# A change to a kernel

A Trainium2 kernel in raw Bass. Each change is traced through the code before it is run; then its result is given, and at the end why.

## The inputs

From the reference program:

~~~python
kernel_name = 'mk_xattn_seq_d4_seqx_r2_28bf42'
~~~

The reference program's inputs, by name, type and shape:

~~~text
x: float32 [4, 1024, 512]
ctx_2048: float32 [4, 64, 1024]
mask_S_fk1: float32 [1024]
mask_S_fk0: float32 [1024]
L0_xattn_wq: float32 [512, 512]
L0_xattn_wk: float32 [1024, 128]
L0_xattn_wv: float32 [1024, 128]
L0_xattn_wo: float32 [512, 512]
L0_xattn_norm_w: float32 [512]
L1_xattn_Wq: float32 [512, 1024]
L1_xattn_Wk: float32 [1024, 1024]
L1_xattn_Wv: float32 [1024, 1024]
L1_xattn_Wo: float32 [1024, 512]
L1_xattn_bo: float32 [512]
L1_xattn_token_indices_A: int32 [2]
L1_xattn_token_indices_B: int32 [2]
L2_xattn_wq: float32 [512, 512]
L2_xattn_wk: float32 [1024, 128]
L2_xattn_wv: float32 [1024, 128]
L2_xattn_wo: float32 [512, 512]
L2_xattn_norm_w: float32 [512]
L3_xattn_Wq: float32 [512, 1024]
L3_xattn_Wk: float32 [1024, 1024]
L3_xattn_Wv: float32 [1024, 1024]
L3_xattn_Wo: float32 [1024, 512]
L3_xattn_bo: float32 [512]
L3_xattn_token_indices_A: int32 [2]
L3_xattn_token_indices_B: int32 [2]
~~~

## The kernel

This version passes the check below. Parts that the changes do not touch are left out, as marked.

~~~python
from contextlib import ExitStack
import numpy as np
import concourse.bass as bass
from concourse import mybir
F32 = mybir.dt.float32
F32R = mybir.dt.float32r
I32 = mybir.dt.int32
ALU = mybir.AluOpType
ACT = mybir.ActivationFunctionType
AX_X = mybir.AxisListType.X
P = 128
BATCH = 4
TOKENS = 1024
D = 512
DC = D // P
KEYS = 64
CTX = 1024
CC = CTX // P
HEADS = 16
KVH = 4
HD_G = D // HEADS
HK = HEADS * KEYS
KC = HK // P
BLK = 512
NBLK = TOKENS // BLK
TT = BLK // P
HALF = 512
HH = HALF // KEYS
STEPS = 8
PAIRS = 2
ITS = PAIRS * BATCH
G_SCALE = float(np.float32(1.0) / np.sqrt(np.float32(HD_G)))
M_SCALE = 0.125
SUPPRESS = 20.0
EPS = 1e-5
AUX = TT * NBLK * KEYS + DC
def bass_cross_attention_stack(nc, xT, ctxT, wkvM, wkvG, wqG, woG, wqM, woM, normw, bo, masks, idx, xs):
    ctx = ExitStack()
    with ctx:
        def sb(name, shape, dt=F32):
            return ctx.enter_context(nc.sbuf_tensor(name, shape, dt))
        def sem(name):
            return ctx.enter_context(nc.semaphore(name))
        sFM = nc.dram_tensor("s_fm", (PAIRS, KC, DC, P, BATCH, P), F32, kind="Internal").ap()
        sFN = nc.dram_tensor("s_fn", (PAIRS, KC, BATCH // 2, 2, P, D), F32, kind="Internal").ap()
        sKG = nc.dram_tensor("s_kg", (PAIRS, BATCH, 2, P, KEYS), F32, kind="Internal").ap()
        sVG = nc.dram_tensor("s_vg", (PAIRS, BATCH, KEYS, P), F32, kind="Internal").ap()
        sAux = nc.dram_tensor("s_aux", (PAIRS, P, AUX), F32, kind="Internal").ap()
        foldM = sb("foldM", [P, 2, DC, HK], F32R)
        foldN = sb("foldN", [P, 2, KC, D], F32R)
        qT = foldM[:, :, :, HALF:HK]
        oT = foldN[:, :, KC - 2:KC, :]
        X = [sb(f"x{b}", [P, DC, BLK]) for b in range(NBLK)]
        xhl = sb("xhl", [P, 2, DC, BLK], F32R)
        xqhl = sb("xqhl", [P, 2, 2, BLK], F32R)
        xsq = sb("xsq", [P, 2, BLK])
        sqsum = sb("sqsum", [P, BLK])
        prob = [sb(f"prob{b}", [P, TT, HK]) for b in range(2)]
        pT = sb("pT", [P, 2, 2, BLK], F32R)
        pF = sb("pF", [P, 2, BLK])
        kG = sb("kG", [P, 2, HK], F32R)
        vG = sb("vG", [P, KC, P])
        wqo = sb("wqo", [P, 2, DC, D], F32R)
        wraw = sb("wraw", [P, DC, D])
        ring = sb("ring", [P, 4, BLK])
        spare = sb("spare", [P, BLK])
        aux = sb("aux", [P, AUX])
        ident = sb("ident", [P, P])
# ... lines 69 to 78 left out
        bias = aux[:, 0:TT * NBLK * KEYS].rearrange("p (t k) -> p t k", k=KEYS)
        bout = aux[:, TT * NBLK * KEYS:AUX]
        def bank(name):
            return ctx.enter_context(nc.psum_tensor(name, [P, 512], F32))
        OB = [bank(f"OB{c}") for c in range(4)]
        TB = bank("TB")
        MX = bank("MX")
        SB = [bank(f"SB{i}") for i in range(2)]
        FB = [OB[2], OB[3], TB, MX]
        names = ("ctx_in cx_hi cx_lo w_hi w_lo made taken g_hi kv_hi f_hi f_lo folded ev_a ev_d "
                 "ld_w ws_scaled ws_hi ws_lo c_in c_norm "
                 "c_made c_f c_eq c_m1 c_m2 c_m3 c_both c_sel c_scale bias_a bias_b aux_st zero idented ld_vg "
                 "ld_kg ld_x0 ld_x1 ld_aux stored0 stored1 scores copied biased maxed evac "
                 "exped hsummed summed normed trans prodd pt_hi pt_lo mixed ot_hi ot_lo outd xnew xb_hi xb_lo_p xb_lo_d "
                 "qchunk qd q_hi q_lo x_hi x_lo x_sq rmsd sq_added powd invd fold_hi fa_lo fb_lo").split()
        S = {n: sem("s_" + n) for n in names}
        w_in = [sem(f"s_w_in{i}") for i in range(4)]
        f_in = [sem(f"s_f_in{i}") for i in range(4)]
        f_st = [sem(f"s_f_st{i}") for i in range(2)]
        wg_in = [sem(f"s_wg_in{i}") for i in range(2)]
        g_st = [sem(f"s_g_st{i}") for i in range(PAIRS)]
        ld_ring = [sem(f"s_ld_ring{i}") for i in range(4)]
        block = ctx.enter_context(nc.Block())
        cx = prob[0][:, 0:2, :].rearrange("p a (b n) -> p (a b) n", n=BATCH * KEYS)
        w32 = [prob[1][:, s, :].rearrange("p (c m) -> p c m", c=CC) for s in range(4)]
        wG = X[0][:, :, :].rearrange("p a n -> p (a n)").rearrange("p (s c m) -> p s c m", s=2, c=CC)
        cxhl = xhl[:, :, :, :].rearrange("p s a (b n) -> p s (a b) n", n=BATCH * KEYS)
        flatN = foldN[:, :, :, :].rearrange("p s c n -> p (s c n)")
        whl = [flatN[:, i * 2048:(i + 1) * 2048].rearrange("p (s c m) -> p s c m", s=2, c=CC) for i in range(4)]
        f32 = [X[1][:, i, :] for i in range(4)]
        fhl = [pT[:, i, :, :] for i in range(2)]
        kv = [foldM[:, :, i, 0:BATCH * KEYS] for i in range(2)]
        stK = [xqhl[:, lp, 0, :].rearrange("p (s n) -> p s n", s=2) for lp in range(PAIRS)]
        stV = [pF[:, lp, 0:2 * P].rearrange("p (h n) -> p h n", h=2) for lp in range(PAIRS)]
        kG4 = kG[:, :, :].rearrange("p s (j n) -> p s j n", j=KVH)
        cst = sqsum[:, 0:64]
        idxi = small[:, 56:64].bitcast(I32)
        GROUP = 3
        MASKED = 2 * PAIRS * KC
        AFTER = 3
        EARLY = MASKED - STEPS
        ALL = PAIRS * GROUP + MASKED
        def g_step(lp, i):
            return i if lp == 0 else GROUP + (AFTER + i + 1) + i
        def m_step(n):
            return GROUP + n + min(max(n - AFTER, 0), GROUP)
        def staged(n):
            if n % 2 == 0:
                return ring if n < 8 else X[0]
            if n < EARLY:
                return prob[0][:, 2:4, :].rearrange("p a (o n) -> p (a o) n", n=BLK)
            return wraw
        def own(n, i, r):
            if n // KC % 2 == 0:
                flat = staged(n)[:, 2 * i:2 * i + 2, :].rearrange("p o (b h k) -> p (o b) h k", b=BATCH, h=2)
                return flat[:, :, r, :], FB[2 * i + r][:, :].rearrange("p (ob k) -> p ob k", k=KEYS)
            return staged(n)[:, 2 * i + r, :], FB[2 * i + r][:, :]
        def t_bank(ph, t):
            return MX if ph in (0, 3) and t % 2 else TB
        def fold_part(i, part):
            if i < 8:
                return foldM[:, part, i % 4, (i // 4) * HALF:(i // 4 + 1) * HALF]
            return foldN[:, part, i - 8, :]
        @block.sync
        def _(sp):
            sp.dma_start(cx, ctxT).then_inc(S["ctx_in"], 16)
            for n in range(2):
                sp.dma_start(wG[:, n], wkvG[0, n]).then_inc(wg_in[n], 16)
            def w_load(n):
                if n >= 4:
                    sp.wait_ge(S["w_lo"], n - 3)
                sp.dma_start(w32[n % 4], wkvM[n]).then_inc(w_in[n % 4], 16)
            def f_load(n):
                if n >= 4:
                    sp.wait_ge(S["f_lo"], n - 3)
                src = (wqM if n // KC % 2 == 0 else woM)[n // (2 * KC), n % KC]
                sp.dma_start(f32[n % 4], src).then_inc(f_in[n % 4], 16)
            def f_store(n):
                lp, t = n // (2 * KC), n % KC
                for i in range(2):
                    sp.wait_ge(S["ev_a"], 2 * n + i + 1)
                    sp.wait_ge(S["ev_d"], 2 * n + i + 1)
                    if n // KC % 2 == 0:
                        dst = sFM[lp, t, 2 * i:2 * i + 2].rearrange("o p b n -> p o (b n)")
                    else:
                        dst = sFN[lp, t, i].rearrange("r p d -> p r d")
                    sp.dma_start(dst, staged(n)[:, 2 * i:2 * i + 2, :]).then_inc(f_st[n % 2], 16)
            def g_store(lp, i):
                sp.wait_ge(S["taken"], g_step(lp, i) + 1)
                if i == 0:
                    for b in range(BATCH):
                        sp.dma_start(sKG[lp, b].rearrange("s p k -> p s k"),
                                     stK[lp][:, :, b * KEYS:(b + 1) * KEYS].bitcast(F32)).then_inc(g_st[lp], 16)
                else:
                    sp.dma_start(sVG[lp, 2 * (i - 1):2 * i].rearrange("b k n -> (b k) n"),
                                 stV[lp][:, i - 1]).then_inc(g_st[lp], 16)
            def kg_load(it):
                for r in range(4):
                    sp.dma_start(kG4[32 * r:32 * r + 32, :, :, KEYS * r:KEYS * (r + 1)].bitcast(F32),
                                 sKG.rearrange("l b s (j d) k -> (l b) d s j k", d=HD_G)[it]).then_inc(S["ld_kg"], 16)
            def vg_load(it):
                for a in range(2):
                    for odd in range(2):
                        col = HD_G * (2 * odd + a)
                        sp.dma_start(vG[64 * a:64 * a + 64, odd::2, col:col + HD_G],
                                     sVG.rearrange("l b k (g d) -> (l b) k g d", d=HD_G)[it]).then_inc(S["ld_vg"], 16)
            for n in range(4):
                w_load(n)
                if n < 2:
# ... lines 188 to 191 left out
            sp.dma_start(cst[:, 0:16], masks).then_inc(S["c_in"], 16)
            sp.dma_start(cst[:, 24:32], bo).then_inc(S["c_in"], 16)
            for n in range(4, MASKED + 9):
                if n < MASKED:
                    w_load(n)
                if n == 5:
                    for i in range(GROUP):
                        g_store(0, i)
                    for i in range(2):
                        sp.dma_start(wG[:, i], wkvG[1, i]).then_inc(wg_in[i], 16)
                    f_load(2)
                    f_load(3)
                if 0 <= n - 12 < GROUP:
                    g_store(1, n - 12)
                if n >= 9:
                    f_store(n - 9)
                if 4 <= n - 3 < MASKED:
                    f_load(n - 3)
                if n == 11:
                    sp.dma_start(wraw[:, :, :], wqG[0]).then_inc(S["ld_w"], 16)
                if n == 19:
                    sp.wait_ge(S["zero"], 2)
                    for i in range(PAIRS):
                        sp.wait_ge(g_st[i], (BATCH + 2) * 16)
                    kg_load(0)
                if n == 21:
                    vg_load(0)
                if n == 20:
                    sp.wait_ge(f_st[0], 4 * 32)
                if 20 <= n < 20 + DC:
                    sp.dma_start(ring[:, n - 20, :], xT[0, 0, :, n - 20, :]).then_inc(ld_ring[n - 20], 16)
                if n == MASKED:
                    for c in range(DC):
                        sp.wait_ge(S["x_lo"], c + 1)
                        sp.wait_ge(S["x_sq"], c + 1)
                        sp.dma_start(ring[:, c, :], xT[0, 1, :, c, :]).then_inc(ld_ring[c], 16)
            sp.wait_ge(f_st[1], 16 * 32)
            sp.wait_ge(S["ws_lo"], DC)
            sp.dma_start(wraw[:, :, :], woG[0]).then_inc(S["ld_w"], 16)
            sp.wait_ge(f_st[0], 16 * 32)
            sp.dma_start(X[0][:, :, :], xT[0, 0]).then_inc(S["ld_x0"], 16)
            def body(it, lp, first, last):
                b = it - BATCH * lp
                nxt = (it + 1) // BATCH
                def x_of(blk):
                    return xs[it, blk] if lp else xT[it, blk]
                def ring_load(slot, src, *waits):
                    for name, count in waits:
                        sp.wait_ge(S[name], count)
                    sp.dma_start(ring[:, slot, :], src).then_inc(ld_ring[slot], 16)
                def half(hf, c):
                    return sFM[lp, 4 * hf:4 * hf + 4, c, :, b, :].rearrange("t p n -> p t n")
                def half_load(hf, c, *waits):
                    for name, count in waits:
                        sp.wait_ge(S[name], count)
                    sp.dma_start(ring[:, c, :].rearrange("p (t n) -> p t n", t=4), half(hf, c)).then_inc(ld_ring[c], 16)
                if not first:
                    sp.wait_ge(S["scores"], 32 * it - 16)
                    kg_load(it)
                    for c in range(DC):
                        ring_load(c, x_of(0)[:, c, :], ("fb_lo", 12 * it + c - 3))
                    vg_load(it)
                    sp.wait_ge(S["ws_lo"], 8 * it + 4)
                    sp.dma_start(wraw[:, :, :], woG[lp]).then_inc(S["ld_w"], 16)
                    for c in range(DC):
                        half_load(0, c, ("x_lo", 8 * it + c + 1), ("x_sq", 8 * it + c + 1))
                    sp.wait_ge(S["stored0"], 16 * it)
                    sp.dma_start(X[0][:, :, :], x_of(0)).then_inc(S["ld_x0"], 16)
                    for c in range(DC):
                        ring_load(c, x_of(1)[:, c, :], ("fa_lo", 4 * it + c + 1))
                else:
                    for c in range(DC):
                        half_load(0, c, ("x_lo", c + 5), ("x_sq", c + 5))
                if first:
                    sp.wait_ge(S["aux_st"], 2 * 16)
                else:
                    sp.wait_ge(S["xnew"], 16 * it)
                sp.dma_start(aux[:, :], sAux[lp]).then_inc(S["ld_aux"], 16)
                if not first:
                    sp.wait_ge(S["stored1"], 16 * it)
                sp.dma_start(X[1][:, :, :], x_of(1)).then_inc(S["ld_x1"], 16)
                for c in range(DC):
                    if first:
                        half_load(1, c, ("fa_lo", c + 1))
                    else:
                        half_load(1, c, ("x_lo", 8 * it + c + 5), ("x_sq", 8 * it + c + 5))
                if not last:
                    sp.wait_ge(S["ws_lo"], 8 * it + 8)
                    sp.dma_start(wraw[:, :, :], wqG[nxt]).then_inc(S["ld_w"], 16)
                for t in range(KC):
                    sp.wait_ge(S["fb_lo"], 12 * it + t + 1)
                    for r in range(2):
                        sp.dma_start(ring[64 * r:64 * r + 64, t % 4, :],
                                     sFN[lp, t, b // 2, r, 64 * (b % 2):64 * (b % 2) + 64, :]).then_inc(ld_ring[t % 4], 16)
            for it in range(ITS):
                body(it, it // BATCH, it == 0, it == ITS - 1)
            sp.wait_ge(S["stored0"], 16 * ITS)
            sp.wait_ge(S["stored1"], 16 * (ITS - 1 + DC))
        @block.tensor
        def _(pe):
            def three(out, a_hi, a_lo, b_hi, b_lo, start, stop):
                pe.matmul(out, a_hi, b_hi, start=start, stop=False)
                pe.matmul(out, a_hi, b_lo, start=False, stop=False)
                return pe.matmul(out, a_lo, b_hi, start=False, stop=stop)
            pe.wait_ge(S["ctx_in"], 16)
            def g_made(lp, i):
                step = g_step(lp, i)
                if step >= 2:
                    pe.wait_ge(S["taken"], step - 1)
                if i < 2:
                    pe.wait_ge(wg_in[i], 16 * (lp + 1))
                for c in range(CC):
                    if i == 0:
                        last = pe.matmul(OB[step % 2][:, 0:BATCH * KEYS], wG[:, 0, c, :], cx[:, c, :],
                                         start=(c == 0), stop=(c == CC - 1))
                    else:
                        last = pe.matmul(OB[step % 2][:, 0:P], cx[:, c, (i - 1) * P:i * P], wG[:, 1, c, :],
                                         start=(c == 0), stop=(c == CC - 1))
                last.then_inc(S["made"], 1)
            def m_made(n):
                step = m_step(n)
                pe.wait_ge(S["taken"], step - 1)
                if n == 0:
                    pe.wait_ge(S["cx_lo"], 2)
                if n == EARLY:
                    pe.wait_ge(S["q_lo"], 4)
                pe.wait_ge(S["w_lo"], n + 1)
                for c in range(CC):
                    last = three(OB[step % 2][:, 0:BATCH * KEYS], whl[n % 4][:, 0, c, :], whl[n % 4][:, 1, c, :],
                                 cxhl[:, 0, c, :], cxhl[:, 1, c, :], c == 0, c == CC - 1)
                last.then_inc(S["made"], 1)
            def folding(n):
                pe.wait_ge(S["taken"], m_step(n) + 1)
                pe.wait_ge(S["f_lo"], n + 1)
                w, x = fhl[n % 2], kv[n % 2]
                parts = ((0, 0), (0, 1), (1, 0))
                for i in range(2):
                    if n > 0:
                        pe.wait_ge(S["ev_a"], 2 * n + i - 1)
                        pe.wait_ge(S["ev_d"], 2 * n + i - 1)
                    for a in range(2 if n // KC % 2 == 0 else 1):
                        for m, (p, q) in enumerate(parts):
                            for r in range(2):
# ... lines 335 to 339 left out
                                else:
                                    last = pe.matmul(FB[2 * i + r][:, :], x[rows, p, i * P:(i + 1) * P], w[rows, q, :],
                                                     start=(m == 0), stop=(m == 2))
                    last.then_inc(S["folded"], 1)
            for i in range(GROUP):
                g_made(0, i)
# ... lines 346 to 353 left out
            def q_bound(it, ph, first):
                k = 4 * it + ph
                a = 2 * it + ph
                for c in range(DC):
# ... lines 358 to 364 left out
                    if ph == 0:
                        pe.wait_ge(S["ws_lo"], 8 * it + c + 1)
                    pe.wait_ge(S["x_lo"], 4 * a + c + 1)
                    for j in range(4):
                        if c == 0 and first:
                            if j == 0:
                                pe.wait_ge(S["taken"], ALL if ph else ALL - STEPS)
                            elif j == 2:
                                pe.wait_ge(S["ev_a"], (2 * MASKED if ph else 2 * EARLY) - 1)
                            elif j == 3:
                                pe.wait_ge(S["ev_d"], (2 * MASKED if ph else 2 * EARLY) - 1)
                        elif c == 0:
                            pe.wait_ge(S["xnew"], 4 * (k - 2) + j + 1)
# ... lines 378 to 391 left out
            def transposes(it, ph, t, first, tail=False):
# ... lines 393 to 395 left out
                if first and ph == 1 and t == 0:
                    pe.wait_ge(S["ev_a"], 2 * MASKED)
                elif ph == 3 and t == 1:
                    pe.wait_ge(S["ot_lo"], 8 * it + 8)
# ... lines 400 to 411 left out
            def open_out(it, ph, c, tail=False):
                k = 4 * it + ph
                if ph < 2 and not tail:
                    pe.wait_ge(S["q_lo"], 4 * (2 * it + ph) + c + 1)
                else:
                    pe.wait_ge(S["xnew"], 4 * (k - 2) + c + 1)
# ... lines 418 to 430 left out
            def mixing(it, ph, j, first):
                k = 4 * it + ph
                pe.wait_ge(S["pt_hi"], 8 * (k - 1) + 2 * j + 2)
                if j == 0:
                    pe.wait_ge(S["ld_vg"], 64 * (it + 1))
                    if first and ph == 1:
                        pe.wait_ge(S["ev_d"], 2 * MASKED)
                if j > 0 or ph == 2:
                    pe.wait_ge(S["ot_lo"], 4 * (2 * it + ph - 1) + j)
# ... lines 440 to 443 left out
            def out_part(it, ph, j, part):
                a = 2 * it + ph - 1
                pe.wait_ge(S["ot_lo"], 4 * a + j + 1)
                if ph == 1 and part == 0:
                    pe.wait_ge(S["ws_lo"], 8 * it + 4 + j + 1)
                for c in (2 * part, 2 * part + 1):
                    if j == 0:
                        open_out(it, ph, c)
                    last = three(OB[c][:, :], wqo[:, 0, j, c * P:(c + 1) * P], wqo[:, 1, j, c * P:(c + 1) * P],
                                 oT[:, 0, j % 2, :], oT[:, 1, j % 2, :], j == 0, j == 3)
                    if j == 3:
                        last.then_inc(S["outd"], 1)
            def scores(it, ph, u, first):
# ... lines 457 to 472 left out
                if ph < 2:
                    a = 2 * it + ph
                    if u == 0:
                        pe.wait_ge(S["ld_kg"], 64 * (it + 1))
                    for i in range(2):
                        j = 2 * hf + i
# ... lines 479 to 494 left out
            def grouped_first(it):
                for u in range(STEPS):
                    scores(it, 0, u, True)
                    m_made(EARLY + u)
                    if u > 0:
                        folding(EARLY + u - 1)
                folding(MASKED - 1)
            def grouped_masked(it, tail=False):
                for u in range(STEPS):
                    if u % 2 == 0 and u > 0:
                        transposes(it, 0, u, False, tail)
                        transposes(it, 0, u + 1, False, tail)
                    if u > 0:
                        product(it, 0, u - 1, False, tail)
                    if not tail:
                        scores(it, 0, u, False)
                product(it, 0, KC - 1, False, tail)
# ... lines 512 to 555 left out
            def body(it, first):
                q_bound(it, 0, first)
                if first:
                    grouped_first(it)
                else:
                    grouped_masked(it)
                q_bound(it, 1, first)
                grouped_grouped(it, first)
                masked_grouped(it, first)
                masked_masked(it, first)
# ... lines 566 to 570 left out
        def _(act):
            def w_hi(n):
                act.wait_ge(w_in[n % 4], 16 * (n // 4 + 1))
                if n >= 4:
                    act.wait_ge(S["made"], m_step(n - 4) + 1)
                act.activation(whl[n % 4][:, 0], w32[n % 4], ACT.Copy).then_inc(S["w_hi"], 1)
            def f_hi(n):
                act.wait_ge(f_in[n % 4], 16 * (n // 4 + 1))
                if n >= 2:
                    act.wait_ge(S["folded"], 2 * (n - 1))
                act.activation(fhl[n % 2][:, 0, :], f32[n % 4], ACT.Copy).then_inc(S["f_hi"], 1)
            def kv_hi(n):
                act.wait_ge(S["made"], m_step(n) + 1)
                if n >= 2:
                    act.wait_ge(S["folded"], 2 * (n - 1))
                act.activation(kv[n % 2][:, 0, :], OB[m_step(n) % 2][:, 0:BATCH * KEYS], ACT.Copy).then_inc(S["kv_hi"], 1)
            def taken_out(n):
                for i in range(2):
                    act.wait_ge(S["folded"], 2 * n + i + 1)
                    if n >= 2 and i == 0:
                        act.wait_ge(f_st[n % 2], 32 * (n // 2))
                    if n == EARLY + 1 and i == 0:
                        act.wait_ge(S["ws_lo"], DC)
                    to, out = own(n, i, 0)
                    act.activation(to, out, ACT.Copy).then_inc(S["ev_a"], 1)
            def x_hi(it, ph, c, first):
                a = 2 * it + ph
                act.wait_ge(ld_ring[c], 16 * (8 * it + (ph + 1 if first else 2 * ph + 1)))
                if not (first and ph == 0 and c < 2):
                    act.wait_ge(S["qchunk"], 4 * a + c - 1)
                act.activation(xqhl[:, 0, c % 2, :], ring[:, c, :], ACT.Copy).then_inc(S["x_hi"], 1)
                if c >= 2:
                    act.wait_ge(S["sq_added"], 3 * a + 1)
                elif not (first and ph == 0):
                    act.wait_ge(S["sq_added"], 3 * a - 1 + c)
                act.activation(xsq[:, c % 2, :], ring[:, c, :], ACT.Square).then_inc(S["x_sq"], 1)
            def ws_hi(it, i):
                c = i % DC
                if i < DC:
                    act.wait_ge(S["ws_scaled"], 4 * it + c + 1)
                else:
                    if c == 0:
                        act.wait_ge(S["ld_w"], 32 * (it + 1))
                    if c < DC - 1:
                        act.wait_ge(S["qchunk"], 4 * (2 * it + 1) + c + 1)
                act.activation(wqo[:, 0, c, :], wraw[:, c, :], ACT.Copy).then_inc(S["ws_hi"], 1)
            def g_hi(lp):
                step = g_step(lp, 0)
                act.wait_ge(S["made"], step + 1)
                act.activation(stK[lp][:, 0], OB[step % 2][:, 0:BATCH * KEYS], ACT.Copy).then_inc(S["g_hi"], 1)
            act.wait_ge(S["ctx_in"], 16)
            for h in range(2):
                act.activation(cxhl[:, 0, 4 * h:4 * h + 4, :], cx[:, 4 * h:4 * h + 4, :], ACT.Copy).then_inc(S["cx_hi"], 1)
            for n in range(2):
                w_hi(n)
            g_hi(0)
            for n in range(2, 4):
                w_hi(n)
            f_hi(0)
            for n in range(EARLY):
                kv_hi(n)
                if n == AFTER:
                    g_hi(1)
                w_hi(n + 4)
                if n > 0:
                    taken_out(n - 1)
                f_hi(n + 1)
                if 12 <= n < 12 + DC:
                    ws_hi(0, n - 12)
                if n == 20:
                    for i in range(PAIRS):
                        act.wait_ge(g_st[i], (BATCH + 2) * 16)
                    act.wait_ge(S["bias_b"], PAIRS)
                    x_hi(0, 0, 0, True)
                    x_hi(0, 0, 1, True)
            taken_out(EARLY - 1)
            def exp(it, ph, u):
                k = 4 * it + ph
                act.wait_ge(S["evac"], 8 * k + u + 1)
                own = prob[ph % 2][:, u % 4, (u // 4) * HALF:(u // 4 + 1) * HALF]
                if ph < 2:
                    if u == 0:
                        act.wait_ge(S["invd"], 2 * it + ph + 1)
                    act.activation(own, own, ACT.Exp, scale=inv[ph][:, u % 4:u % 4 + 1]).then_inc(S["exped"], 1)
                else:
                    act.activation(own, own, ACT.Exp).then_inc(S["exped"], 1)
            def q_hi(a):
                for j in range(4):
                    act.wait_ge(S["qd"], 4 * a + j + 1)
                    act.activation(qT[:, 0, j, :], OB[j][:, :], ACT.Copy).then_inc(S["q_hi"], 1)
            def copied(it, ph, u):
                act.wait_ge(S["scores"], 8 * (4 * it + ph) + u + 1)
                act.activation(prob[ph][:, u % 4, (u // 4) * HALF:(u // 4 + 1) * HALF], SB[u % 2][:, :],
                               ACT.Copy).then_inc(S["copied"], 1)
            def pt_hi(it, ph, t):
                act.wait_ge(S["trans"], 8 * (4 * it + ph - 1) + t + 1)
                if ph in (0, 3) and t in (3, 5, 7):
                    act.wait_ge(S["prodd"], 3 * (2 * it - (ph == 0)) + t // 2)
                to = pT[:, t % 2, 0, :] if ph in (0, 3) else pF[:, t % 2, :]
                act.activation(to, t_bank(ph, t)[:, :], ACT.Copy).then_inc(S["pt_hi"], 1)
            def ot_hi(a, j):
                act.wait_ge(S["mixed"], 4 * a + j + 1)
                act.activation(oT[:, 0, j % 2, :], MX[:, :], ACT.Copy).then_inc(S["ot_hi"], 1)
            def part_hi(it, i, first):
                if i < 4:
                    act.wait_ge(ld_ring[i % 4], 16 * (8 * it + (3 if first else 2)))
                else:
                    act.wait_ge(ld_ring[i % 4], 16 * (8 * it + 2 * (1 + i // 4)))
                act.activation(fold_part(i, 0), ring[:, i % 4, :], ACT.Copy).then_inc(S["fold_hi"], 1)
            def xb_hi(it, ph):
                k = 4 * it + ph
                for c in range(DC):
                    act.wait_ge(S["xnew"], 4 * (k - 1) + c + 1)
                    act.activation(xhl[:, 0, c, :], X[ph - 1][:, c, :], ACT.Copy).then_inc(S["xb_hi"], 1)
            def store(it, blk):
                act.wait_ge(S["xnew"], 16 * it + 4 * (3 + blk))
                act.dma_start(xs[it + BATCH, blk], X[blk][:, :, :]).then_inc(S[f"stored{blk}"], 16)
            def body(it, first, last):
                if not first:
# ... lines 690 to 700 left out
                for u in range(STEPS):
                    if not first and u >= 2:
                        pt_hi(it, 0, u)
                    if not first and u == 1:
                        store(it - 1, 0)
                    if u == 6:
                        x_hi(it, 1, 0, first)
                        x_hi(it, 1, 1, first)
                    if first and u == 0:
                        act.wait_ge(f_st[1], 32 * EARLY // 2)
                    copied(it, 0, u)
                    if u > 0:
                        exp(it, 0, u - 1)
                    if not first and u < 4:
                        part_hi(it, u, first)
                    if first:
                        kv_hi(EARLY + u)
                        if EARLY + u + 4 < MASKED:
                            w_hi(EARLY + u + 4)
                        if u > 0:
                            taken_out(EARLY + u - 1)
                        if EARLY + u + 1 < MASKED:
                            f_hi(EARLY + u + 1)
                exp(it, 0, STEPS - 1)
                if first:
                    taken_out(MASKED - 1)
                x_hi(it, 1, 2, first)
                pt_hi(it, 1, 0)
                ws_hi(it, DC)
                x_hi(it, 1, 3, first)
                pt_hi(it, 1, 1)
                ws_hi(it, DC + 1)
                ot_hi(2 * it, 0)
                pt_hi(it, 1, 2)
                ws_hi(it, DC + 2)
                if not first:
                    store(it - 1, 1)
# ... lines 738 to 793 left out
            for c in range(DC):
                act.wait_ge(S["xnew"], 16 * ITS - 4 + c + 1)
                act.dma_start(xs[ITS - 1 + BATCH, 1, :, c, :], X[1][:, c, :]).then_inc(S["stored1"], 16)
        @block.vector
        def _(dve):
            def lo_part(out, psum, hi):
                return dve.tensor_tensor(out, psum, hi.bitcast(F32), ALU.subtract)
            dve.memset(gscale, G_SCALE).then_inc(S["idented"], 1)
            dve.memset(ones, 1.0).then_inc(S["idented"], 1)
            dve.memset(small[:, 12:16], -0.5).then_inc(S["idented"], 1)
            dve.memset(kG[:, :, :].bitcast(F32), 0.0).then_inc(S["zero"], 1)
            dve.memset(vG[:, :, :], 0.0).then_inc(S["zero"], 1)
            def w_lo(n):
                dve.wait_ge(S["w_hi"], n + 1)
                lo_part(whl[n % 4][:, 1], w32[n % 4], whl[n % 4][:, 0]).then_inc(S["w_lo"], 1)
            def f_lo(n):
                dve.wait_ge(S["f_hi"], n + 1)
                lo_part(fhl[n % 2][:, 1, :], f32[n % 4], fhl[n % 2][:, 0, :]).then_inc(S["f_lo"], 1)
            def g_out(lp, i):
                bank = OB[g_step(lp, i) % 2]
                if i == 0:
                    dve.wait_ge(S["g_hi"], lp + 1)
                    lo_part(stK[lp][:, 1], bank[:, 0:BATCH * KEYS], stK[lp][:, 0]).then_inc(S["taken"], 1)
                else:
                    dve.wait_ge(S["made"], g_step(lp, i) + 1)
                    dve.tensor_copy(stV[lp][:, i - 1], bank[:, 0:P]).then_inc(S["taken"], 1)
            def kv_lo(n):
                dve.wait_ge(S["kv_hi"], n + 1)
                lo_part(kv[n % 2][:, 1, :], OB[m_step(n) % 2][:, 0:BATCH * KEYS], kv[n % 2][:, 0, :]).then_inc(S["taken"], 1)
            def taken_out(n):
                for i in range(2):
                    dve.wait_ge(S["folded"], 2 * n + i + 1)
                    if n >= 2 and i == 0:
                        dve.wait_ge(f_st[n % 2], 32 * (n // 2))
                    if n == EARLY + 1 and i == 0:
                        dve.wait_ge(S["ws_lo"], DC)
                    to, out = own(n, i, 1)
                    dve.tensor_copy(to, out).then_inc(S["ev_d"], 1)
            for h in range(2):
                dve.wait_ge(S["cx_hi"], h + 1)
                lo_part(cxhl[:, 1, 4 * h:4 * h + 4, :], cx[:, 4 * h:4 * h + 4, :], cxhl[:, 0, 4 * h:4 * h + 4, :]
                        ).then_inc(S["cx_lo"], 1)
            for n in range(2):
                w_lo(n)
            for i in range(GROUP):
                g_out(0, i)
            for n in range(2, 4):
                w_lo(n)
            f_lo(0)
            for n in range(EARLY):
                kv_lo(n)
                if 0 <= n - AFTER < GROUP:
                    g_out(1, n - AFTER)
                w_lo(n + 4)
                if n > 0:
                    taken_out(n - 1)
                f_lo(n + 1)
            taken_out(EARLY - 1)
            def pt_lo(it, ph, t):
                dve.wait_ge(S["pt_hi"], 8 * (4 * it + ph - 1) + t + 1)
                lo_part(pT[:, t % 2, 1, :], t_bank(ph, t)[:, :], pT[:, t % 2, 0, :]).then_inc(S["pt_lo"], 1)
            def ot_lo(a, j):
                dve.wait_ge(S["ot_hi"], 4 * a + j + 1)
                lo_part(oT[:, 1, j % 2, :], MX[:, :], oT[:, 0, j % 2, :]).then_inc(S["ot_lo"], 1)
            def part_lo(it, i):
                dve.wait_ge(S["fold_hi"], 16 * it + i + 1)
                lo_part(fold_part(i, 1), ring[:, i % 4, :], fold_part(i, 0)).then_inc(S["fa_lo"], 1)
            def q_lo(it, ph):
                a = 2 * it + ph
                for j in range(4):
                    if j == 3:
                        dve.wait_ge(S["qchunk"], 4 * a + 4)
                        dve.tensor_scalar(inv[ph], SB[1][:, 0:TT], 1.0 / D, EPS, ALU.mult, ALU.add
                                          ).then_inc(S["rmsd"], 1)
                    dve.wait_ge(S["q_hi"], 4 * a + j + 1)
                    lo_part(qT[:, 1, j, :], OB[j][:, :], qT[:, 0, j, :]).then_inc(S["q_lo"], 1)
# ... lines 870 to 891 left out
            def sums(it, ph, u, first):
                k = 4 * it + ph
                dve.wait_ge(S["exped"], 8 * k + u + 1)
                own = prob[ph % 2][:, u % 4, (u // 4) * HALF:(u // 4 + 1) * HALF].rearrange("p (h k) -> p h k", k=KEYS)
                if not (first and ph == 0 and u < 2):
                    dve.wait_ge(S["summed"], 8 * k + u - 1)
                dve.reduce_sum(hsum[u % 2], own, AX_X).then_inc(S["hsummed"], 1)
                dve.wait_ge(S["hsummed"], 8 * k + u + 1)
                if not (first and ph == 0 and u < 2):
                    dve.wait_ge(S["normed"], 8 * k + u - 1)
                dve.reciprocal(rsum[u % 2], hsum[u % 2]).then_inc(S["summed"], 1)
# ... lines 903 to 914 left out
            def xb_lo(it, ph):
                for c in (2, 3):
                    dve.wait_ge(S["xb_hi"], 4 * (2 * it + ph - 1) + c + 1)
                    lo_part(xhl[:, 1, c, :], X[ph - 1][:, c, :], xhl[:, 0, c, :]).then_inc(S["xb_lo_d"], 1)
# ... lines 919 to 993 left out
        def _(pool):
# ... lines 995 to 1001 left out
            def ws_scale(it, c, lp):
                if c == 0:
                    pool.wait_ge(S["ld_w"], 32 * it + 16)
                pool.tensor_tensor(wraw[:, c, :], wraw[:, c, :],
                                   norms[:, 4 * lp + c:4 * lp + c + 1].broadcast_to([P, D]), ALU.mult
                                   ).then_inc(S["ws_scaled"], 1)
            def ws_lo(it, i):
                c = i % DC
                pool.wait_ge(S["ws_hi"], 8 * it + i + 1)
                pool.tensor_tensor(wqo[:, 1, c, :], wraw[:, c, :], wqo[:, 0, c, :].bitcast(F32), ALU.subtract
                                   ).then_inc(S["ws_lo"], 1)
            keys = xsq[:, 0, 0:2 * KEYS].rearrange("p (w k) -> p w k", w=2)
            sel = [xsq[:, 1, i * KEYS:(i + 1) * KEYS] for i in range(8)]
# ... lines 1015 to 1072 left out
            def less_max(it, ph, u):
                own = prob[ph % 2][:, u % 4, (u // 4) * HALF:(u // 4 + 1) * HALF].rearrange("p (h k) -> p h k", k=KEYS)
                pool.wait_ge(S["maxed"], 8 * (4 * it + ph) + u + 1)
                pool.tensor_tensor(own, own, hmax[u % 2].unsqueeze(2).broadcast_to([P, HH, KEYS]), ALU.subtract
                                   ).then_inc(S["evac"], 1)
            def norm(it, ph, u):
                own = prob[ph % 2][:, u % 4, (u // 4) * HALF:(u // 4 + 1) * HALF].rearrange("p (h k) -> p h k", k=KEYS)
                pool.wait_ge(S["summed"], 8 * (4 * it + ph) + u + 1)
                pool.tensor_tensor(own, own, rsum[u % 2].unsqueeze(2).broadcast_to([P, HH, KEYS]), ALU.mult
                                   ).then_inc(S["normed"], 1)
# ... lines 1083 to 1099 left out
            def part_lo(it, i):
                pool.wait_ge(S["fold_hi"], 16 * it + i + 1)
                pool.tensor_tensor(fold_part(i, 1), ring[:, i % 4, :], fold_part(i, 0).bitcast(F32), ALU.subtract
                                   ).then_inc(S["fb_lo"], 1)
            def xb_lo(it, ph):
                for c in (0, 1):
                    pool.wait_ge(S["xb_hi"], 4 * (2 * it + ph - 1) + c + 1)
                    pool.tensor_tensor(xhl[:, 1, c, :], X[ph - 1][:, c, :], xhl[:, 0, c, :].bitcast(F32),
                                       ALU.subtract).then_inc(S["xb_lo_p"], 1)
            def inverse(it, ph):
                a = 2 * it + ph
                pool.wait_ge(S["rmsd"], a + 1)
                pool.tensor_tensor(inv[ph], inv[ph], mhalf, ALU.pow).then_inc(S["powd"], 1)
                pool.wait_ge(S["powd"], a + 2)
                pool.tensor_tensor(inv[ph], inv[ph], gscale, ALU.mult).then_inc(S["invd"], 1)
            def body(it, first, nxt):
                x_lo(it, 0, 0, first)
                x_lo(it, 0, 1, first)
                if not first:
                    norm(it - 1, 3, STEPS - 3)
                x_lo(it, 0, 2, first)
                x_lo(it, 0, 3, first)
                if not first:
                    norm(it - 1, 3, STEPS - 2)
                    norm(it - 1, 3, STEPS - 1)
                inverse(it, 0)
                for u in range(STEPS):
                    if u == STEPS - 1:
                        x_lo(it, 1, 0, first)
                        x_lo(it, 1, 1, first)
                    less_max(it, 0, u)
                    if u > 0:
                        norm(it, 0, u - 1)
                x_lo(it, 1, 2, first)
                norm(it, 0, STEPS - 1)
                x_lo(it, 1, 3, first)
                for i in range(DC - 1):
                    ws_lo(it, DC + i)
                inverse(it, 1)
                for u in range(STEPS):
                    less_max(it, 1, u)
                    if 0 < u < STEPS - 1:
                        norm(it, 1, u - 1)
                    if u == 0:
                        ws_lo(it, 2 * DC - 1)
                xb_lo(it, 1)
                norm(it, 1, STEPS - 2)
                norm(it, 1, STEPS - 1)
                for u in range(STEPS - 2):
                    if u < 2:
                        part_lo(it, 4 + 2 * u)
                        part_lo(it, 5 + 2 * u)
                    else:
                        part_lo(it, 6 + u)
                        if nxt is not None:
                            ws_scale(it + 1, u - 2, nxt)
                    norm(it, 2, u)
                xb_lo(it, 2)
                norm(it, 2, STEPS - 2)
                norm(it, 2, STEPS - 1)
                for u in range(STEPS - 2):
                    if u < 4:
                        part_lo(it, 12 + u)
                    if u >= 2 and nxt is not None:
                        ws_lo(it + 1, u - 2)
                    if u < STEPS - 3:
                        norm(it, 3, u)
# ... lines 1167 to 1171 left out
def _chunked(w):
    return w.reshape(-1, P, w.shape[1]).transpose(1, 0, 2)
def kernel(**inputs):
# ... lines 1175 to 1197 left out
    for name, a in data.items():
        a = _np.ascontiguousarray(a)
        arrays[f"in_{name}_dram"] = a
        args.append(nc.dram_tensor(f"in_{name}_dram", a.shape, _mybir.dt.from_np(a.dtype), kind="ExternalInput").ap())
    shape = (ITS + BATCH, NBLK, P, DC, BLK)
    args.append(nc.dram_tensor("out_0_dram", shape, _mybir.dt.float32, kind="ExternalOutput").ap())
# ... lines 1204 to 1208 left out
~~~

## The check

Each version is built for the chip and then run in the instruction-level simulator with its race detector on. The run must end, and the outputs must be finite and agree with the reference within bounds. A version can fail by a data race, a semaphore race, a deadlock, NaN or inf, wrong values, a read of memory that it has not written, or a refusal by the build. The simulator fills memory that was never written with NaN and refuses most reads of bytes that still belong to an earlier tile. The race detector takes semaphore waits and drains, with what follows from them, as order. Queue order serves between TensorE's matmuls and transposes, except in the row-tile case below; on another engine it does not order a compute instruction's write after an earlier compute instruction's read, whatever the distance. It also counts as data races, when nothing orders them, two engines on one PSUM bank and 32-partition quadrant, reads included; two matmuls from different row tiles of one tiling mode into one bank and quadrant; and two Pool instructions in which different Q7 cores both read or both write the same 16 partitions, the cores being counted from each operand's start partition. A wait on an engine's compute instruction covers its earlier compute instructions. Most reads of SBUF or PSUM bytes last written under another tensor's name are refused, padding included.

## Change 1, to the kernel above

~~~diff
--- before.py
+++ after.py
@@ -43,7 +43,7 @@
             return ctx.enter_context(nc.semaphore(name))
         sFM = nc.dram_tensor("s_fm", (PAIRS, KC, DC, P, BATCH, P), F32, kind="Internal").ap()
         sFN = nc.dram_tensor("s_fn", (PAIRS, KC, BATCH // 2, 2, P, D), F32, kind="Internal").ap()
-        sKG = nc.dram_tensor("s_kg", (PAIRS, BATCH, 2, P, KEYS), F32, kind="Internal").ap()
+        sKG = nc.dram_tensor("s_kg", (PAIRS, P, 2, BATCH, KEYS), F32, kind="Internal").ap()
         sVG = nc.dram_tensor("s_vg", (PAIRS, BATCH, KEYS, P), F32, kind="Internal").ap()
         sAux = nc.dram_tensor("s_aux", (PAIRS, P, AUX), F32, kind="Internal").ap()
         foldM = sb("foldM", [P, 2, DC, HK], F32R)
@@ -85,7 +85,7 @@
         MX = bank("MX")
         SB = [bank(f"SB{i}") for i in range(2)]
         FB = [OB[2], OB[3], TB, MX]
-        names = ("ctx_in cx_hi cx_lo w_hi w_lo made taken g_hi kv_hi f_hi f_lo folded ev_a ev_d "
+        names = ("cx_hi cx_lo w_hi w_lo made taken g_hi kv_hi f_hi f_lo folded ev_a ev_d "
                  "ld_w ws_scaled ws_hi ws_lo c_in c_norm "
                  "c_made c_f c_eq c_m1 c_m2 c_m3 c_both c_sel c_scale bias_a bias_b aux_st zero idented ld_vg "
                  "ld_kg ld_x0 ld_x1 ld_aux stored0 stored1 scores copied biased maxed evac "
@@ -94,8 +94,9 @@
         S = {n: sem("s_" + n) for n in names}
         w_in = [sem(f"s_w_in{i}") for i in range(4)]
         f_in = [sem(f"s_f_in{i}") for i in range(4)]
-        f_st = [sem(f"s_f_st{i}") for i in range(2)]
-        wg_in = [sem(f"s_wg_in{i}") for i in range(2)]
+        f_st = [sem(f"s_f_st{i}") for i in range(6)]
+        wg_in = [sem(f"s_wg_in{i}") for i in range(4)]
+        cx_in = [sem(f"s_cx_in{i}") for i in range(2)]
         g_st = [sem(f"s_g_st{i}") for i in range(PAIRS)]
         ld_ring = [sem(f"s_ld_ring{i}") for i in range(4)]
         block = ctx.enter_context(nc.Block())
@@ -122,12 +123,17 @@
             return i if lp == 0 else GROUP + (AFTER + i + 1) + i
         def m_step(n):
             return GROUP + n + min(max(n - AFTER, 0), GROUP)
+        lower = prob[0][:, 0:2, :].rearrange("p a (o n) -> p (a o) n", n=BLK)
+        upper = prob[0][:, 2:4, :].rearrange("p a (o n) -> p (a o) n", n=BLK)
+        STAGES = (ring, lower, upper, X[0], wraw, X[1])
+        HOME = ((0, 2, 4, 0, 2, 4, 0, 2, 3, 1, 0, 2) + (3, 1, 2) * 4
+                + (4, 3, 4, 3, 4, 3, 5, 3))
         def staged(n):
-            if n % 2 == 0:
-                return ring if n < 8 else X[0]
-            if n < EARLY:
-                return prob[0][:, 2:4, :].rearrange("p a (o n) -> p (a o) n", n=BLK)
-            return wraw
+            return STAGES[HOME[n]]
+        def uses(n):
+            return HOME[:n].count(HOME[n])
+        def stores(home):
+            return HOME.count(home)
         def own(n, i, r):
             if n // KC % 2 == 0:
                 flat = staged(n)[:, 2 * i:2 * i + 2, :].rearrange("p o (b h k) -> p (o b) h k", b=BATCH, h=2)
@@ -135,15 +141,20 @@
             return staged(n)[:, 2 * i + r, :], FB[2 * i + r][:, :]
         def t_bank(ph, t):
             return MX if ph in (0, 3) and t % 2 else TB
+        def kg_part(it, r):
+            src = sKG[it // BATCH].rearrange("(j d) s b k -> b d s j k", d=HD_G)[it % BATCH]
+            return kG4[32 * r:32 * r + 32, :, :, KEYS * r:KEYS * (r + 1)].bitcast(F32), src
         def fold_part(i, part):
             if i < 8:
                 return foldM[:, part, i % 4, (i // 4) * HALF:(i // 4 + 1) * HALF]
             return foldN[:, part, i - 8, :]
         @block.sync
         def _(sp):
-            sp.dma_start(cx, ctxT).then_inc(S["ctx_in"], 16)
-            for n in range(2):
-                sp.dma_start(wG[:, n], wkvG[0, n]).then_inc(wg_in[n], 16)
+            for h in range(2):
+                sp.dma_start(cx[:, 4 * h:4 * h + 4], ctxT[:, 4 * h:4 * h + 4]).then_inc(cx_in[h], 16)
+                sp.dma_start(wG[:, 0, 4 * h:4 * h + 4], wkvG[0, 0, :, 4 * h:4 * h + 4]).then_inc(wg_in[h], 16)
+            for h in range(2):
+                sp.dma_start(wG[:, 1, 4 * h:4 * h + 4], wkvG[0, 1, :, 4 * h:4 * h + 4]).then_inc(wg_in[2 + h], 16)
             def w_load(n):
                 if n >= 4:
                     sp.wait_ge(S["w_lo"], n - 3)
@@ -162,20 +173,17 @@
                         dst = sFM[lp, t, 2 * i:2 * i + 2].rearrange("o p b n -> p o (b n)")
                     else:
                         dst = sFN[lp, t, i].rearrange("r p d -> p r d")
-                    sp.dma_start(dst, staged(n)[:, 2 * i:2 * i + 2, :]).then_inc(f_st[n % 2], 16)
+                    sp.dma_start(dst, staged(n)[:, 2 * i:2 * i + 2, :]).then_inc(f_st[HOME[n]], 16)
             def g_store(lp, i):
                 sp.wait_ge(S["taken"], g_step(lp, i) + 1)
                 if i == 0:
-                    for b in range(BATCH):
-                        sp.dma_start(sKG[lp, b].rearrange("s p k -> p s k"),
-                                     stK[lp][:, :, b * KEYS:(b + 1) * KEYS].bitcast(F32)).then_inc(g_st[lp], 16)
+                    sp.dma_start(sKG[lp].rearrange("p s b k -> p s (b k)"), stK[lp].bitcast(F32)).then_inc(g_st[lp], 16)
                 else:
                     sp.dma_start(sVG[lp, 2 * (i - 1):2 * i].rearrange("b k n -> (b k) n"),
                                  stV[lp][:, i - 1]).then_inc(g_st[lp], 16)
             def kg_load(it):
                 for r in range(4):
-                    sp.dma_start(kG4[32 * r:32 * r + 32, :, :, KEYS * r:KEYS * (r + 1)].bitcast(F32),
-                                 sKG.rearrange("l b s (j d) k -> (l b) d s j k", d=HD_G)[it]).then_inc(S["ld_kg"], 16)
+                    sp.dma_start(*kg_part(it, r)).then_inc(S["ld_kg"], 16)
             def vg_load(it):
                 for a in range(2):
                     for odd in range(2):
@@ -198,26 +206,28 @@
                     for i in range(GROUP):
                         g_store(0, i)
                     for i in range(2):
-                        sp.dma_start(wG[:, i], wkvG[1, i]).then_inc(wg_in[i], 16)
+                        for h in range(2):
+                            sp.dma_start(wG[:, i, 4 * h:4 * h + 4], wkvG[1, i, :, 4 * h:4 * h + 4]).then_inc(wg_in[2 * i + h], 16)
                     f_load(2)
                     f_load(3)
                 if 0 <= n - 12 < GROUP:
                     g_store(1, n - 12)
                 if n >= 9:
                     f_store(n - 9)
+                if n - 9 == MASKED - 3:
+                    sp.wait_ge(f_st[4], 32 * stores(4))
+                    sp.wait_ge(S["ws_lo"], DC)
+                    sp.dma_start(wraw[:, :, :], woG[0]).then_inc(S["ld_w"], 16)
+                    sp.wait_ge(S["zero"], 2)
+                    sp.wait_ge(g_st[0], 3 * 16)
+                    vg_load(0)
                 if 4 <= n - 3 < MASKED:
                     f_load(n - 3)
-                if n == 11:
+                if n == 14:
+                    sp.wait_ge(f_st[4], 32 * 2)
                     sp.dma_start(wraw[:, :, :], wqG[0]).then_inc(S["ld_w"], 16)
-                if n == 19:
-                    sp.wait_ge(S["zero"], 2)
-                    for i in range(PAIRS):
-                        sp.wait_ge(g_st[i], (BATCH + 2) * 16)
-                    kg_load(0)
-                if n == 21:
-                    vg_load(0)
                 if n == 20:
-                    sp.wait_ge(f_st[0], 4 * 32)
+                    sp.wait_ge(f_st[0], 32 * stores(0))
                 if 20 <= n < 20 + DC:
                     sp.dma_start(ring[:, n - 20, :], xT[0, 0, :, n - 20, :]).then_inc(ld_ring[n - 20], 16)
                 if n == MASKED:
@@ -225,10 +235,7 @@
                         sp.wait_ge(S["x_lo"], c + 1)
                         sp.wait_ge(S["x_sq"], c + 1)
                         sp.dma_start(ring[:, c, :], xT[0, 1, :, c, :]).then_inc(ld_ring[c], 16)
-            sp.wait_ge(f_st[1], 16 * 32)
-            sp.wait_ge(S["ws_lo"], DC)
-            sp.dma_start(wraw[:, :, :], woG[0]).then_inc(S["ld_w"], 16)
-            sp.wait_ge(f_st[0], 16 * 32)
+            sp.wait_ge(f_st[3], 32 * stores(3))
             sp.dma_start(X[0][:, :, :], xT[0, 0]).then_inc(S["ld_x0"], 16)
             def body(it, lp, first, last):
                 b = it - BATCH * lp
@@ -267,7 +274,9 @@
                 else:
                     sp.wait_ge(S["xnew"], 16 * it)
                 sp.dma_start(aux[:, :], sAux[lp]).then_inc(S["ld_aux"], 16)
-                if not first:
+                if first:
+                    sp.wait_ge(f_st[5], 32 * stores(5))
+                else:
                     sp.wait_ge(S["stored1"], 16 * it)
                 sp.dma_start(X[1][:, :, :], x_of(1)).then_inc(S["ld_x1"], 16)
                 for c in range(DC):
@@ -293,14 +302,16 @@
                 pe.matmul(out, a_hi, b_hi, start=start, stop=False)
                 pe.matmul(out, a_hi, b_lo, start=False, stop=False)
                 return pe.matmul(out, a_lo, b_hi, start=False, stop=stop)
-            pe.wait_ge(S["ctx_in"], 16)
+            pe.wait_ge(cx_in[0], 16)
             def g_made(lp, i):
                 step = g_step(lp, i)
                 if step >= 2:
                     pe.wait_ge(S["taken"], step - 1)
-                if i < 2:
-                    pe.wait_ge(wg_in[i], 16 * (lp + 1))
                 for c in range(CC):
+                    if i < 2 and c % 4 == 0:
+                        pe.wait_ge(wg_in[2 * i + c // 4], 16 * (lp + 1))
+                    if lp == 0 and i == 0 and c == 4:
+                        pe.wait_ge(cx_in[1], 16)
                     if i == 0:
                         last = pe.matmul(OB[step % 2][:, 0:BATCH * KEYS], wG[:, 0, c, :], cx[:, c, :],
                                          start=(c == 0), stop=(c == CC - 1))
@@ -587,10 +598,12 @@
             def taken_out(n):
                 for i in range(2):
                     act.wait_ge(S["folded"], 2 * n + i + 1)
-                    if n >= 2 and i == 0:
-                        act.wait_ge(f_st[n % 2], 32 * (n // 2))
-                    if n == EARLY + 1 and i == 0:
+                    if uses(n) and i == 0:
+                        act.wait_ge(f_st[HOME[n]], 32 * uses(n))
+                    if n == EARLY and i == 0:
                         act.wait_ge(S["ws_lo"], DC)
+                    if HOME[n] == 5 and i == 0:
+                        act.wait_ge(S["f_lo"], MASKED)
                     to, out = own(n, i, 0)
                     act.activation(to, out, ACT.Copy).then_inc(S["ev_a"], 1)
             def x_hi(it, ph, c, first):
@@ -618,8 +631,8 @@
                 step = g_step(lp, 0)
                 act.wait_ge(S["made"], step + 1)
                 act.activation(stK[lp][:, 0], OB[step % 2][:, 0:BATCH * KEYS], ACT.Copy).then_inc(S["g_hi"], 1)
-            act.wait_ge(S["ctx_in"], 16)
             for h in range(2):
+                act.wait_ge(cx_in[h], 16)
                 act.activation(cxhl[:, 0, 4 * h:4 * h + 4, :], cx[:, 4 * h:4 * h + 4, :], ACT.Copy).then_inc(S["cx_hi"], 1)
             for n in range(2):
                 w_hi(n)
@@ -635,11 +648,16 @@
                 if n > 0:
                     taken_out(n - 1)
                 f_hi(n + 1)
-                if 12 <= n < 12 + DC:
-                    ws_hi(0, n - 12)
+                if 15 <= n < 15 + DC:
+                    ws_hi(0, n - 15)
+                if 12 <= n < 16:
+                    if n == 12:
+                        act.wait_ge(S["zero"], 2)
+                        act.wait_ge(g_st[0], 3 * 16)
+                    act.dma_start(*kg_part(0, n - 12)).then_inc(S["ld_kg"], 16)
                 if n == 20:
                     for i in range(PAIRS):
-                        act.wait_ge(g_st[i], (BATCH + 2) * 16)
+                        act.wait_ge(g_st[i], 3 * 16)
                     act.wait_ge(S["bias_b"], PAIRS)
                     x_hi(0, 0, 0, True)
                     x_hi(0, 0, 1, True)
@@ -707,7 +725,8 @@
                         x_hi(it, 1, 0, first)
                         x_hi(it, 1, 1, first)
                     if first and u == 0:
-                        act.wait_ge(f_st[1], 32 * EARLY // 2)
+                        act.wait_ge(f_st[1], 32 * stores(1))
+                        act.wait_ge(f_st[2], 32 * stores(2))
                     copied(it, 0, u)
                     if u > 0:
                         exp(it, 0, u - 1)
@@ -823,9 +842,9 @@
             def taken_out(n):
                 for i in range(2):
                     dve.wait_ge(S["folded"], 2 * n + i + 1)
-                    if n >= 2 and i == 0:
-                        dve.wait_ge(f_st[n % 2], 32 * (n // 2))
-                    if n == EARLY + 1 and i == 0:
+                    if uses(n) and i == 0:
+                        dve.wait_ge(f_st[HOME[n]], 32 * uses(n))
+                    if n == EARLY and i == 0:
                         dve.wait_ge(S["ws_lo"], DC)
                     to, out = own(n, i, 1)
                     dve.tensor_copy(to, out).then_inc(S["ev_d"], 1)
~~~

### Trace

1. Hunks in order.
 - sKG becomes (PAIRS, P, 2, BATCH, KEYS).
 - `ctx_in` is dropped. `cx_in` has 2 semaphores, `wg_in` 4, `f_st` 6.
 - `STAGES`/`HOME`/`uses`/`stores` choose one of six staging buffers for each n.
 - `kg_part` is added.
 - The cx and wG loads are halved.
 - `f_store` increments `f_st[HOME[n]]`. `g_store` writes K with one DMA.
 - wqG[0] moves to n=14. woG[0] and vg_load(0) move to n=38. kg_load(0) moves to the ACT queue.
 - The sync end waits and the X[1] load wait change.
 - PE waits for halves. `taken_out` on ACT and DVE waits per home. ws_hi moves to 15..18. copied(0,0,0) waits on f_st[1] and f_st[2].

2. HOME by hand: 12 entries, then (3,1,2) four times for 12..23, then 8 for 24..31, so 32 = MASKED.
 - ring: 0,3,6,10 (4 uses)
 - lower: 9,13,16,19,22 (5)
 - upper: 1,4,7,11,14,17,20,23 (8)
 - X[0]: 8,12,15,18,21,25,27,29,31 (9)
 - wraw: 2,5,24,26,28 (5)
 - X[1]: 30 (1)
 The sum is 32. Each view is [P,4,512]; the own() merge (o b) has strides 512 and 128 in all six, so it is legal.

3. K layout. stK[lp] is [P,2,256] with column b*64+k, and the target `p s (b k)` agrees. kg_part gives [b] of `b d s j k` = [32,2,4,64] from partition row j*32+d. The destination kG4 slice is [32,2,4,64]. These are the same elements as before. g_st now totals 1+2 = 3 DMAs, 48, and every g_st wait says 3*16.

4. Input halves. wG[:,0,h] increments wg_in[h] and wG[:,1,h] increments wg_in[2+h]. PE waits `wg_in[2 * i + c // 4]` at c=0 and c=4. i=2 reuses wG[:,1], already waited for at i=1. The pair 1 reload follows `taken` >= 3, after all three g_made(0,·). cx half 1 is waited for at c=4, and ACT waits cx_in[h] for each half. All are single full counts.

5. Does lower destroy cx? The first write is taken_out(9), after folded 19, hence after taken m_step(9)+1 = 16. g_step(1,2) = 11 is the last reader on PE. The DVE cx_lo reads are ordered through `cx_lo` >= 2 into m_made(0). wG in X[0]: first write is n=8, m_step 14, again past step 11. Both are covered by those waits.

6. Reuse on one home. For n=3, both engines wait f_st[0] >= 32. For n=15, uses is 2 (8,12), so 64. For n=31, uses is 8, so 256. A later store on that home needs the ev_a and ev_d that follow these waits, so no later DMA can fill a count. This satisfies the Trainium skill's DMA page, where only the full count means data landed.

7. wraw. Stores 2 and 5 give f_st[4] = 64; sync at n=14 has issued f_store(5) just before waiting for that, then loads wqG. ws_scale, ws_hi and ws_lo use it. taken_out(24) waits `ws_lo` >= DC on both engines. At n=38 f_store(28) (n=37) is already issued, so 160 can be reached, then woG loads with ld_w going 16 to 32. The first threshold was consumed before `ws_lo` reached 4.

8. Can the pipeline stall? Store m is issued at sync m+9. Sync 32 does f_store(23), f_load(29) needing f_lo 26, then the x waits. ACT at u=0 waits 5*32 and 8*32, both ending in stores up to 23; f_store(23) comes before f_load(29), so there is no cycle. taken_out(26) at u=3 needs store 24 (sync 33, ev from u=1). taken_out(31) needs store 29, issued at n=38 before the new waits. ACT at n=15 needs ws_scaled, from wqG issued at sync 14; sync must already be at 19 for w_hi(19). The hidden Pool prologue is unchanged. These counts progress.

9. Lost waits on sync: f_st[1], f_st[2] and g_st[1] are no longer waited for there. Are DRAM reads still ordered? sFM half 0 contains t=1, home 2. half_load(0,c) waits `x_sq` >= c+5; x_sq 5 comes from ACT x_hi(0,1,0) at u=6, after its u=0 waits on f_st[1] and f_st[2]. ACT also waited for both g_st at n=20. sync itself waits for homes 0, 4, 3, and 5 before X[1]. Every sFM, sFN, sKG and sVG read therefore has a path.

10. kG and vG: ACT waits zero >= 2 and g_st[0] >= 48, then issues four DMAs, ld_kg = 64, which scores awaits. The ACT queue is HWDGE and these are plain copies. kg_load(1) on sync waits scores 16. vg_load(0) at n=38 gives 64 before mixing. xqhl stays intact until x_hi at n=20 after both g_st, and those cover the K stores.

11. X[1] for n=30. f32 lives there. ACT's taken_out(30) at u=7 waits f_lo >= 32; f_hi(31) was issued at u=6, so no cycle shows. ACT writes rows 0 and 2. DVE writes rows 1 and 3 without a printed wait on f_lo. Row 1 was last read by f_lo(29), covered by folding(30), which needs f_lo >= 31. Row 3 is read by f_lo(31), and queue order does not serve for a write after a read. Does another DVE wait intervene? folding(30) does not need f_lo(31).

12. The DVE first-body order is left out. If it follows the ACT order, evac and sums of u=7 stand between f_lo(31) and taken_out(30). sums contains `dve.wait_ge(S["hsummed"], 8 * k + u + 1)`, a wait on a DVE instruction issued later than f_lo(31), which would cover it. Printed lines establish no race; they do not fully close it either.

13. Final loads: X[0] waits f_st[3] >= 288, including store 31 at n=40, the last trip of range(4, 41). X[1] waits f_st[5] >= 32. ring at n=20 waits 128, with f_store(10) issued at n=19. Semaphores grow by seven net, and no SBUF tensor is added.

14. Forecast: no certain fault is found. The riskiest new access is the DVE write of X[1] row 3 in taken_out(30); the likely closing line is the `hsummed` self-wait in sums, at a place that is not printed. The DRAM reads are closed by x_sq after ACT's f_st waits. A pass is the more probable outcome, with a data race as the alternative.

Verdict before the run: it passes the check (chance of passing: 77 in 100).

### Result

The version passed the check.

## Why change 1 passed

A near version failed with a semaphore race:

~~~text
SemaphoreRace: Activation (I-11155) waits for semaphore $100 s_ctx_in >= 16, which can be met by SP (I-52) (incremented it to 16) and also by SP (I-54) (incremented it to 32): on hardware the wait may pass after either.
~~~

From that version to this one (the hunks that bear on the fault; one other is left out):

~~~diff
--- before.py
+++ after.py
@@ -86,5 +86,5 @@
         SB = [bank(f"SB{i}") for i in range(2)]
         FB = [OB[2], OB[3], TB, MX]
-        names = ("ctx_in cx_hi cx_lo w_hi w_lo made taken g_hi kv_hi f_hi f_lo folded ev_a ev_d "
+        names = ("cx_hi cx_lo w_hi w_lo made taken g_hi kv_hi f_hi f_lo folded ev_a ev_d "
                  "ld_w ws_scaled ws_hi ws_lo c_in c_norm "
                  "c_made c_f c_eq c_m1 c_m2 c_m3 c_both c_sel c_scale bias_a bias_b aux_st zero idented ld_vg "
@@ -96,5 +96,6 @@
         f_in = [sem(f"s_f_in{i}") for i in range(4)]
         f_st = [sem(f"s_f_st{i}") for i in range(6)]
-        wg_in = [sem(f"s_wg_in{i}") for i in range(2)]
+        wg_in = [sem(f"s_wg_in{i}") for i in range(4)]
+        cx_in = [sem(f"s_cx_in{i}") for i in range(2)]
         g_st = [sem(f"s_g_st{i}") for i in range(PAIRS)]
         ld_ring = [sem(f"s_ld_ring{i}") for i in range(4)]
@@ -151,8 +152,8 @@
         def _(sp):
             for h in range(2):
-                sp.dma_start(cx[:, 4 * h:4 * h + 4], ctxT[:, 4 * h:4 * h + 4]).then_inc(S["ctx_in"], 16)
-                sp.dma_start(wG[:, 0, 4 * h:4 * h + 4], wkvG[0, 0, :, 4 * h:4 * h + 4]).then_inc(wg_in[0], 16)
+                sp.dma_start(cx[:, 4 * h:4 * h + 4], ctxT[:, 4 * h:4 * h + 4]).then_inc(cx_in[h], 16)
+                sp.dma_start(wG[:, 0, 4 * h:4 * h + 4], wkvG[0, 0, :, 4 * h:4 * h + 4]).then_inc(wg_in[h], 16)
             for h in range(2):
-                sp.dma_start(wG[:, 1, 4 * h:4 * h + 4], wkvG[0, 1, :, 4 * h:4 * h + 4]).then_inc(wg_in[1], 16)
+                sp.dma_start(wG[:, 1, 4 * h:4 * h + 4], wkvG[0, 1, :, 4 * h:4 * h + 4]).then_inc(wg_in[2 + h], 16)
             def w_load(n):
                 if n >= 4:
@@ -207,5 +208,5 @@
                     for i in range(2):
                         for h in range(2):
-                            sp.dma_start(wG[:, i, 4 * h:4 * h + 4], wkvG[1, i, :, 4 * h:4 * h + 4]).then_inc(wg_in[i], 16)
+                            sp.dma_start(wG[:, i, 4 * h:4 * h + 4], wkvG[1, i, :, 4 * h:4 * h + 4]).then_inc(wg_in[2 * i + h], 16)
                     f_load(2)
                     f_load(3)
@@ -302,5 +303,5 @@
                 pe.matmul(out, a_hi, b_lo, start=False, stop=False)
                 return pe.matmul(out, a_lo, b_hi, start=False, stop=stop)
-            pe.wait_ge(S["ctx_in"], 16)
+            pe.wait_ge(cx_in[0], 16)
             def g_made(lp, i):
                 step = g_step(lp, i)
@@ -309,7 +310,7 @@
                 for c in range(CC):
                     if i < 2 and c % 4 == 0:
-                        pe.wait_ge(wg_in[i], 32 * lp + 16 + 4 * c)
+                        pe.wait_ge(wg_in[2 * i + c // 4], 16 * (lp + 1))
                     if lp == 0 and i == 0 and c == 4:
-                        pe.wait_ge(S["ctx_in"], 32)
+                        pe.wait_ge(cx_in[1], 16)
                     if i == 0:
                         last = pe.matmul(OB[step % 2][:, 0:BATCH * KEYS], wG[:, 0, c, :], cx[:, c, :],
@@ -632,5 +633,5 @@
                 act.activation(stK[lp][:, 0], OB[step % 2][:, 0:BATCH * KEYS], ACT.Copy).then_inc(S["g_hi"], 1)
             for h in range(2):
-                act.wait_ge(S["ctx_in"], 16 * (h + 1))
+                act.wait_ge(cx_in[h], 16)
                 act.activation(cxhl[:, 0, 4 * h:4 * h + 4, :], cx[:, 4 * h:4 * h + 4, :], ACT.Copy).then_inc(S["cx_hi"], 1)
             for n in range(2):
~~~

The place most easily broken is the split of the input loads into halves. Two DMAs now fill `cx`, and a reader of the first half must not be released by the second. This version gives each half its own semaphore: `.then_inc(cx_in[h], 16)`, with `act.wait_ge(cx_in[h], 16)` before each half is read, and PE waiting `cx_in[0]` at the start and `cx_in[1]` at c == 4. Each count of 16 has one source.

In the near version both `cx` halves incremented `ctx_in`, and waits asked for 16 and 32. The message names it: the Activation wait for `s_ctx_in >= 16` "can be met by SP (I-52) (incremented it to 16) and also by SP (I-54) (incremented it to 32)". The deciding rule is in the message, and the Trainium skill's DMA page gives the reason: with two DMAs in flight on one semaphore, early engine completions of the second can fill the count of the first.

The near version shared `wg_in[0]` and `wg_in[1]` between halves in the same way; its message does not name them. Here there are four, waited at `16 * (lp + 1)`, and the second load of each follows the first pair's use, since `g_store(0, i)` waits on `taken`. One more hunk between the versions is left out above; the message does not name anything in it.

On a chip. No chip run of this version is shown, and a pass in the simulator leaves that open.

The trace in hindsight. Step 4 decided it: "All are single full counts" is the property that the near version lacked. Steps 8 and 12 rested on left-out lines, the Pool prologue and the DVE order in the first body. The pass settles for the simulator the doubt of step 11 about X[1] row 3 against `f_lo(31)`, and the doubt about a stall; which hidden line orders that write stays unseen, and the `hsummed` wait is likely.

To carry over. When one DMA is split into parts that are waited for separately, check that each part in flight has its own semaphore, or that the next increment is ordered after the earlier wait or after the increments which that wait counts.
